# A change to a kernel

A Trainium2 kernel in raw Bass. Each change is traced through the code before it is run; then its result is given, and at the end why.

## The inputs

From the reference program:

~~~python
kernel_name = 'mk_gnn_ffn_d2_gnn_r16_b091b0'
~~~

The reference program's inputs, by name, type and shape:

~~~text
x: float32 [6250, 256]
src: int32 [100000]
dst: int32 [100000]
edge_type_16: int32 [100000]
edge_weight: float32 [100000]
edge_weight1: float32 [100000, 1]
L0_gnn_W: float32 [256, 256]
L0_gnn_b: float32 [256]
L0_ffn_attention_mask: float32 [8, 1, 1, 256]
L0_ffn_wr: float32 [256, 1]
L0_ffn_br: float32 [1]
L0_ffn_w1: float32 [256, 1024]
L0_ffn_b1: float32 [1024]
L0_ffn_w2: float32 [1024, 256]
L0_ffn_b2: float32 [256]
L1_gnn_weight: float32 [16, 256, 256]
L1_gnn_gate_weight: float32 [16, 256, 1]
L1_ffn_Wg: float32 [256, 8]
L1_ffn_bg: float32 [8]
L1_ffn_W1: float32 [8, 256, 1024]
L1_ffn_b1: float32 [8, 1024]
L1_ffn_W2: float32 [8, 1024, 256]
L1_ffn_b2: float32 [8, 256]
~~~

## The kernel

This version passes the check below. Parts that the changes do not touch are left out, as marked.

~~~python
from contextlib import ExitStack
import numpy as np
import concourse.bass as bass
from concourse import mybir
F32 = mybir.dt.float32
F16 = mybir.dt.float16
I32 = mybir.dt.int32
ALU = mybir.AluOpType
ACT = mybir.ActivationFunctionType
AX = mybir.AxisListType
P = 128
D = 256
KC = D // P
BANK = 512
NODES = 6250
WINDOWS = -(-NODES // P)
TILES = WINDOWS + WINDOWS % 2
ROWS = TILES * P
END = WINDOWS * P
EDGES = 100000
EDGE_TILES = -(-EDGES // P)
# ... lines 22 to 25 left out
EXPERTS = 8
TOP = 2
CHOSEN = NODES // 2 - 1
EPS = 1e-5
BATCH = 8
BATCHES = 4
RING = BATCHES * BATCH
STEPS = -(-(EDGE_TILES + WINDOWS - 1) // RING) * RING
STEP_CHUNKS = -(-(STEPS + 4) // P)
# ... lines 35 to 39 left out
NB = STEPS // BATCH
# ... lines 41 to 48 left out
TURNS = NB // 2
SLOTS = TURNS + LATE
SLOT = 5
COLS = 3
LOCAL = 1
SUBS = 2
TOKENS = SUBS * P
PLACE_TILES = (NODES * TOP + EXPERTS * (TOKENS - 1)) // TOKENS
PLACE_TILES += PLACE_TILES % 2
PLACES = PLACE_TILES * TOKENS
# ... lines 59 to 68 left out
GATHER_BYTES = 4 * RING * D + 2 * (64 + 4 * BATCH * P) + 4 * D
# ... lines 70 to 76 left out
class Core:
    def __init__(self, nc, ctx):
        self.nc, self.ctx = nc, ctx
        self.at = -(-nc.sbuf_base // 64) * 64
        self.arrived = [self.sem(f"arrived{k}") for k in range(BATCHES)]
# ... lines 82 to 89 left out
    def sb(self, name, shape, dt, at=None):
        size = int(np.prod(shape[1:])) * mybir.dt.size(dt)
        if at is None:
            at, self.at = self.at, self.at + -(-size // 64) * 64
        assert at + size <= self.nc.sbuf_usable_end, (name, at + size, self.nc.sbuf_usable_end)
        return self.nc.alloc_sbuf_tensor_at(name, shape, dt, offset=at, align_bytes=4)
    def work(self):
        return Work(self)
    def hold(self, eng, which, sem, value):
        eng.wait_ge(sem, value)
        eng.sem_inc(self.held[which], 1)
class Work:
    def __init__(self, core, at=None):
        self.core, self.at = core, core.at if at is None else at
    def sb(self, name, shape, dt):
        size = int(np.prod(shape[1:])) * mybir.dt.size(dt)
        t = self.core.sb(name, shape, dt, at=self.at)
        self.at += -(-size // 64) * 64
        return t
# ... lines 109 to 132 left out
def prelude(core, t, dram, free, spare, load):
# ... lines 134 to 136 left out
    before = w.sb("before_window", [WINDOWS - 1, EDGE_ROWS], F32)
# ... lines 138 to 150 left out
    count, prior, number, early = (w.sb(f"slot_{k}", [1, SLOTS], F32) for k in ("count", "prior", "number", "early"))
# ... lines 152 to 154 left out
    FIELDS = 3
    edges = spare.sb("step_edges", [P, STEP_CHUNKS * FIELDS * P], I32)
# ... lines 157 to 178 left out
    steps_to = t["step_cols"][:, :].rearrange("p (s f) -> p s f", f=COLS)
# ... lines 180 to 186 left out
    with nc.Block() as block:
# ... lines 188 to 223 left out
        def _(act):
# ... lines 225 to 236 left out
            def fields(r):
                k0, k1 = FILLS[r]
                act.wait_ge(turned, 4 + r)
                at = banks[:, 6:6 + k1 - k0, 0:FIELDS * P].rearrange("p k (f s) -> p k f s", s=P)
# ... lines 241 to 255 left out
        def _(pool):
# ... lines 257 to 264 left out
            for k in range(STEP_CHUNKS):
                pool.indirect_dma_start(
                    out=edges[:, k * FIELDS * P:(k + 1) * FIELDS * P], out_offset=None, in_=dram["edges"],
# ... lines 268 to 270 left out
        def _(dve):
# ... lines 272 to 339 left out
            chain(nc.vector.memset(last_f[0:1, WINDOWS - 1:WINDOWS], float(STEPS - 1)))
# ... lines 341 to 364 left out
            e = edges[:, :].rearrange("p (k f e) -> p k f e", f=FIELDS, e=P)
# ... lines 366 to 376 left out
            chain(nc.vector.tensor_tensor(number[:, :], count[:, :], prior[:, :], ALU.mult))
            chain(nc.vector.tensor_copy(slot[:, :, 0], number[:, :]))
            chain(nc.vector.tensor_scalar(prior[:, :], number[:, :], -1.0, 0.0, ALU.add, ALU.max))
            chain(nc.vector.tensor_scalar(prior[:, :], prior[:, :], float(TILES - 1), None, ALU.min))
            chain(nc.vector.tensor_copy(slot[:, :, 1], prior[:, :]))
            for column, behind in ((2, FLUSH), (3, 1), (4, 2)):
                chain(nc.vector.tensor_scalar(early[:, :], number[:, :], float(behind), float(TILES + FLUSH), ALU.is_le, ALU.mult))
                chain(nc.vector.tensor_tensor(prior[:, :], number[:, :], early[:, :], ALU.add))
                chain(nc.vector.tensor_scalar(prior[:, :], prior[:, :], float(-1 - behind), float(TILES - 1), ALU.add, ALU.min))
# ... lines 386 to 395 left out
            chain(nc.vector.tensor_scalar(step_at[:, :], step_at[:, :], RING - 1, None, ALU.bitwise_and))
# ... lines 397 to 407 left out
        def _(pe):
            def turn(n):
                if n in X_CUTS:
                    pe.wait_ge(x_loaded[X_CUTS.index(n)], 16)
# ... lines 412 to 429 left out
            def fields(r):
                k0, k1 = FILLS[r]
                e = edges[:, :].rearrange("p (k f e) -> p k f e", f=FIELDS, e=P)
                for k in range(k0, k1):
                    to = core.bank[6 + k - k0]
                    for f in range(FIELDS):
# ... lines 436 to 473 left out
class Pieces:
    kinds, count = 2, 16
    def __init__(self, core, name, w, cols, views, to, width):
        self.core, self.nc, self.views, self.to, self.width = core, core.nc, views, to, width
# ... lines 478 to 481 left out
    def load(self, sp, kind, n, b):
        view = self.views[kind]
        at = view[n:n + 1] if isinstance(n, int) else view[bass.ds(n, 1)]
        sp.dma_start(self.stage[b][:, :].rearrange("p (c d) -> p c d", c=view.shape[2]), at.rearrange("n p c d -> p (n c) d")).then_inc(self.came[b], 16)
    def store(self, sp, kind, n, b):
        self.core.hold(sp, "sp", self.lo_done, kind * self.count + n + 1)
        at = self.to[kind][n:n + 1] if isinstance(n, int) else self.to[kind][bass.ds(n, 1)]
        sp.dma_start(at.rearrange("n p d -> p (n d)"), self.halves[b][:, :]).then_inc(self.left[b], 16)
    def first(self, sp):
        for b in range(2):
            sp.sem_inc(self.left[b], 16)
            self.load(sp, 0, b, b)
    def finish(self, sp):
        for b in range(2):
            sp.wait_ge(self.left[b], 16 * (self.kinds * self.count // 2 + 1))
    def halve(self, dve, kind, n, b):
        width = self.width[kind]
        hi, lo = (self.halves[b][:, :].rearrange("p (c j d) -> p c j d", j=2, d=width)[:, :, j, :] for j in range(2))
        stage = self.stage[b][:, :].rearrange("p (c d) -> p c d", d=width)
        dve.wait_ge(self.came[b], (n - b) * 8 + 16)
        self.core.hold(dve, "dve", self.left[b], (n - b) * 8 + 16)
        self.nc.vector.tensor_scalar(hi, stage, W_SCALE, None, ALU.mult).then_inc(self.hi_done, 1)
        dve.wait_ge(self.hi_done, n + 1)
        self.nc.vector.scalar_tensor_tensor(out=lo, in0=stage, scalar=W_SCALE, in1=hi, op0=ALU.mult, op1=ALU.subtract).then_inc(self.lo_done, 1)
def gather(core, t, table, g, out, weights, pieces, follow, then=None, base=None):
# ... lines 507 to 512 stand in the diff
    cols = [w.sb(f"{name}_cols{b}", [P, BATCH * 2], F32) for b in range(PAIR)]
    hot = [w.sb(f"{name}_hot{b}", [P, BATCH * P], F32) for b in range(PAIR)]
    origin = base or w.sb(f"{name}_origin", [P, D], F32)
    arrived = core.arrived
    final = [(TILE_BATCHES - 1 + k) % BATCHES for k in range(2)]
    halves = [LAST_HALF, EDGE_TILES - (TILE_BATCHES - 1) * BATCH - LAST_HALF]
    tiles_of = [BATCH * (-(-(TILE_BATCHES - 1 - b) // BATCHES)) + (halves[final.index(b)] if b in final else 0) for b in range(BATCHES)]
    before = [g * 16 * n for n in tiles_of]
    tiles_in, ring_free = core.sems(f"{name}_tiles_in", f"{name}_ring_free")
    cols_done, hot_done, mm_done, bank_free, copied, zeroed = core.sems(*(
        f"{name}_{k}" for k in ("cols_done", "hot_done", "mm_done", "bank_free", "copied", "zeroed")))
    first, weight, where = ((0, 0, 1), (1, 1, 0))[g]
    sure = "the table is made on the chip from counts"
    core.copied = copied
    def slot_at(m, k, of):
        return t["slot"][0:1, bass.ds(m * SLOT + k, of)]
    def slot_number(eng, m):
        return eng.value_load(slot_at(m, 0, 1), min_val=0, max_val=WINDOWS)
    def slots(eng, step, m, tiles=False, known=None):
        n = slot_number(eng, m) if known is None else known
        with eng.If(n >= 1):
            begun = ()
            if tiles:
                _, begun = nc.values_load_multi_w_load_instructions(slot_at(m, 1, SLOT - 1), engines=[eng.engine], min_val=0, max_val=TILES - 1,
                                                                    skip_runtime_bounds_check_because=sure)
            step(eng, n, *begun)
    def late(eng, step, tiles=False):
        numbers = [slot_number(eng, TURNS + k) for k in range(LATE_FIRST)]
        more = eng.value_load(t["late"][0:1, 0:1], min_val=0, max_val=GROUP_SLOTS)
        for k in range(LATE_FIRST):
            slots(eng, step, TURNS + k, tiles, numbers[k])
        with eng.If(more >= 1):
            with eng.Fori(0, LATE_REST // GROUP_SLOTS) as i:
                any_ = eng.value_load(t["late"][0:1, bass.ds(i, 1)], min_val=0, max_val=GROUP_SLOTS)
                with eng.If(any_ >= 1):
                    with eng.Fori(0, GROUP_SLOTS) as k:
                        slots(eng, step, TURNS + LATE_FIRST + i * GROUP_SLOTS + k, tiles)
    with nc.Block() as block:
        @block.sync
        def _(sp):
# ... lines 553 to 559 left out
            def release(k):
                done = sp.value_load(t["freed"][0:1, bass.ds(k, 1)], min_val=0, max_val=STEPS - 1)
                sp.wait_ge(mm_done, done + 1 + RING)
                sp.sem_inc(ring_free, 1)
            assert TILE_BATCHES == TILE_BATCHES // BATCHES * BATCHES + AHEAD
# ... lines 565 to 568 left out
            def stretch(i, kind, ends):
                for k in range(PER * EACH):
                    q = PER * EACH * i + k
                    if ends and kind == pieces.kinds - 1 and k == PER * EACH - 1:
                        arrive_last()
                    else:
                        arrive(q + AHEAD, PER * EACH // BATCHES * i + (k + AHEAD) // BATCHES, (k + AHEAD) % BATCHES)
                    release(q)
                    if k % EACH == 0:
                        n, p = PER * i + k // EACH - kind * pieces.count, k // EACH
                        pieces.store(sp, kind, n, p % 2)
                        if not ends or p + 2 < PER:
                            pieces.load(sp, kind, n + 2, p % 2)
                        elif kind + 1 < pieces.kinds:
                            pieces.load(sp, kind + 1, p + 2 - PER, p % 2)
            for kind in range(pieces.kinds):
                turns = pieces.count // PER
                with sp.Fori(kind * turns, (kind + 1) * turns - 1) as i:
                    stretch(i, kind, False)
                stretch((kind + 1) * turns - 1, kind, True)
# ... lines 589 to 592 left out
        def _(pool):
            if not base:
                pool.memset(origin[:, :], 0.0).then_inc(zeroed, 1)
            for n in range(EDGE_TILES):
                at = n % RING * D
                group = n // BATCH
                into = arrived[group % BATCHES] if group < TILE_BATCHES - 1 else arrived[final[int(n % BATCH >= halves[0])]]
                if n >= RING and n % BATCH == 0:
                    pool.wait_ge(ring_free, n // BATCH - BATCHES + 1)
# ... lines 602 to 605 left out
        def _(dve):
            dve.sem_inc(hot_done, PAIR)
            if then:
                then.vector_first(dve)
            if follow:
                follow.vector_first(dve)
            def batch(m, b):
                c3 = cols[b][:, :].rearrange("p (s f) -> p s f", f=2)
                core.hold(dve, "dve", mm_done, m * BATCH + BATCH + RING - PAIR * BATCH)
                steps = t["step_cols"][:, bass.ds(m * BATCH * COLS, BATCH * COLS)].rearrange("p (s f) -> p s f", f=COLS)
# ... lines 616 to 622 left out
            for kind in range(pieces.kinds if pieces else 0):
                turns = pieces.count // 2
                with dve.Fori(kind * turns, (kind + 1) * turns) as i:
                    for k in range(2 * EACH):
                        batch(2 * EACH * i + k, k % PAIR)
                        if k % EACH == 1:
                            pieces.halve(dve, kind, 2 * i + k // EACH, k // EACH)
                        if k % 2:
                            slots(dve, follow.vector, EACH * i + k // 2, tiles=True)
            done = pieces.kinds * pieces.count * EACH if pieces else 0
            with dve.Fori(done // PAIR, NB // PAIR) as i:
                for b in range(PAIR):
                    batch(PAIR * i + b, b)
                if follow:
                    slots(dve, follow.vector, i, tiles=True)
            if follow:
                late(dve, follow.vector, tiles=True)
                follow.vector_last(dve, 0)
            if then:
                then.vector(dve)
            else:
                for k in range(1, follow.LAST):
                    follow.vector_last(dve, k)
        @block.tensor
        def _(pe):
            pe.sem_inc(mm_done, RING)
            for b in range(BANKS if base else 0):
# ... lines 650 to 658 stand in the diff
                    at = t["code"][0:1, bass.ds(m * CODE + MSG_AT, BATCH)]
                    _, slot_at = nc.values_load_multi_w_load_instructions(at, engines=[pe.engine], min_val=0, max_val=(RING - 1) * D,
                                                                            skip_runtime_bounds_check_because=sure)
                    pe.wait_ge(hot_done, m + 1 + PAIR)
                    pe.wait_ge(tiles_in, code[MSG_TILES] & 1023)
                    for k in range(BATCH):
                        if k % BANKS == 0:
                            pe.wait_ge(bank_free, (code[BATCH + k // BANKS] & 1023) + 1)
# ... lines 667 to 674 stand in the diff
                pe.wait_ge(bank_free, BANKS + WINDOWS)
                then.tensor(pe)
            else:
                follow.tensor_last(pe, 0)
        @block.scalar
        def _(act):
            def clear(b):
                nc.scalar.activation(core.bank[b][:, 0:D], origin[:, :], ACT.Copy).then_inc(bank_free, 1)
            def close(n):
                ps = core.psum[:, bass.ds((n % BANKS) * BANK, D)]
                last = act.value_load(t["last_step"][0:1, bass.ds(n, 1)], min_val=0, max_val=STEPS - 1)
                core.hold(act, "act", mm_done, last + 1 + RING)
                nc.scalar.activation(tile_of(out, n), ps, ACT.Copy).then_inc(copied, 1)
                core.hold(act, "act", copied, n + 1)
                nc.scalar.activation(ps, origin[:, :], ACT.Copy).then_inc(bank_free, 1)
            def close_from(k, m, start, end):
                with act.If(end - start >= k + 1):
                    n = act.value_load(t["closed"][0:1, bass.ds(m, 1)], min_val=0, max_val=WINDOWS - 1 - k)
                    close(n + k)
# ... lines 694 to 696 left out
            if follow:
                follow.scalar_first(act)
            for b in range(BANKS):
                clear(b)
            with act.Fori(0, TURNS) as i:
# ... lines 702 to 706 left out
                if follow:
                    slots(act, follow.scalar, i, tiles=True)
            act.wait_ge(copied, WINDOWS)
            if follow:
                late(act, follow.scalar, tiles=True)
                follow.scalar_last(act)
# ... lines 713 to 717 left out
        self.core, self.nc, self.xn = core, core.nc, xn
        sb = lambda k, cols: w.sb(f"{name}_{k}", [P, cols], F32)
# ... lines 720 to 755 left out
        self.core, self.nc, self.t, self.w1, self.w2, self.loaded = core, core.nc, t, w1, w2, loaded
        sb = lambda name, cols, dt: w.sb(f"f0_{name}", [P, cols], dt)
# ... lines 758 to 799 left out
        nc, t, hold = self.nc, self.t, self.core.hold
# ... lines 801 to 833 left out
class Score:
    def __init__(self, core, t, w, dram, logits, out):
        self.core, self.nc, self.t, self.logits, self.dram, self.out = core, core.nc, t, logits, dram, out
        self.xn, self.xT = (w.sb(f"sc_{k}", [P, D], F32) for k in ("xn", "xT"))
        self.row = w.sb("sc_row", [P, 2 * D], F16)
        self.wg = w.sb("sc_wg", [P, KC * EXPERTS], F32)
# ... lines 840 to 843 left out
    def vector_first(self, dve):
        for x in (self.xn[:, :], self.xT[:, :], self.row[:, :], self.psT[:, 0:D], self.psL[:, 0:EXPERTS], self.logits[:, WINDOWS * EXPERTS:]):
# ... lines 846 to 859 left out
    def logit(self, dve, n, before_last):
        dve.wait_ge(self.mm_done, n)
        self.nc.vector.tensor_tensor(tile_of(self.logits, before_last, EXPERTS), self.psL[:, 0:EXPERTS], self.t["bg"][:, :], ALU.add).then_inc(self.out_done, 1)
# ... lines 863 to 880 left out
        nc, hold = self.nc, self.core.hold
# ... lines 882 to 902 left out
    def score(self, pe, n):
        pe.wait_ge(self.xT_done, n)
        pe.wait_ge(self.out_done, n)
        for c in range(KC):
            last = pe.matmul(self.psL[:, 0:EXPERTS], self.xT[:, c * P:(c + 1) * P], self.wg[:, c * EXPERTS:(c + 1) * EXPERTS],
                             start=c == 0, stop=c == KC - 1)
        last.then_inc(self.mm_done, 1)
class Choose:
# ... lines 911 to 915 left out
        self.core, self.nc, self.t, self.depth, self.wrel, self.wgate, self.gate_stage, self.dram = core, core.nc, t, depth, wrel, wgate, gate_stage, dram
        self.u, self.hits, self.run = (w.sb(f"ch_{k}", [P, TILES], F32) for k in ("u", "hits", "run"))
# ... lines 918 to 941 left out
        chain = Chain(dve, self.link)
# ... lines 943 to 945 left out
        for half, whole in ((self.ones16, "ones"), (self.before16, "before")):
# ... lines 947 to 950 left out
    def vector(self, dve):
        nc, t, core = self.nc, self.t, self.core
        u, hits, ties, run, bad = self.u, self.hits, self.ties, self.run, self.bad
# ... lines 954 to 956 left out
        chain = Chain(dve, self.link, self.made)
# ... lines 958 to 975 left out
        for r, n in enumerate(self.DIGITS):
            shape = [P, n, TILES]
            at = reach[:, 0:n * TILES].rearrange("p (j n) -> p j n", n=TILES)
            chain(nc.vector.tensor_tensor(cand[:, 0:n], offset[r], bits[:, :].to_broadcast([P, n]), ALU.bitwise_or))
            chain(nc.vector.tensor_tensor(at, u[:, :].unsqueeze(1).to_broadcast(shape),
                                          cand[:, 0:n].bitcast(F32).unsqueeze(2).to_broadcast(shape), ALU.is_ge))
# ... lines 982 to 1013 left out
        t, core, ps = self.t, self.core, self.core.bank[0]
# ... lines 1015 to 1032 left out
def table1(core, t, dram, free, wrel, wgate, wrel_in):
# ... lines 1034 to 1051 left out
    def slots(eng, slot, first):
        first()
        with eng.Fori(0, WINDOWS // 2 - 1) as i:
            for b in range(2):
                slot(2 * i + 1 + b, 1 - b, 2)
        slot(WINDOWS - 2, 1, 1)
        slot(WINDOWS - 1, 0, 0)
    with nc.Block() as block:
        @block.sync
        def _(sp):
# ... lines 1062 to 1073 left out
            with sp.Fori(0, WINDOWS // 2) as i:
# ... lines 1075 to 1080 left out
        def _(dve):
# ... lines 1082 to 1200 left out
            with dve.Fori(0, groups // 2 - 1) as i:
# ... lines 1202 to 1210 left out
        def _(act):
# ... lines 1212 to 1245 left out
            slots(act, slot, first)
        @block.tensor
        def _(pe):
# ... lines 1249 to 1277 left out
                    turn(n + 1, 1 - b)
                for q in range(PAIRS):
                    relations(n, b, q)
                    if q == PAIRS // 2 - 1 and more:
                        logits(n + 1, 1 - b)
            def first():
                for q in range(PAIRS):
                    relations(0, 0, q)
                    if q == 3:
                        turn(1, 1)
                    if q == 5:
                        logits(1, 1)
            turn(0, 0)
            logits(0, 0)
            pe.wait_ge(wrel_in, 16)
            slots(pe, slot, first)
class Place:
    COLS = WINDOWS * EXPERTS
    PICKS = WINDOWS * TOP
    CYCLE = 16
    CYCLES = -(-WINDOWS // CYCLE)
    GROUPS = [range(n, min(n + GROUP, WINDOWS)) for n in range(0, WINDOWS, GROUP)]
    FIELDS = {"number": CYCLE, "index": EXPERTS, "off": PICKS, "within": COLS, "tile_no": PLACE_TILES, "cycle": CYCLES, "behind": 1}
    WIDTH = sum(FIELDS.values())
    @classmethod
    def constants(cls):
        p = np.arange(P)[:, None]
        node = np.arange(WINDOWS)[None, :] * P + p
        every = lambda a: np.broadcast_to(np.asarray(a, np.float32).reshape(1, -1), (P, np.size(a)))
        parts = {
            "number": np.arange(cls.CYCLE)[None, :] * P + p + 1, "index": every(np.arange(EXPERTS) - EXPERTS),
            "off": np.repeat(np.where(node < NODES, 0, P * P), TOP, axis=1),
            "within": every(np.tile(np.arange(WINDOWS) > 0, EXPERTS)), "tile_no": every(np.arange(PLACE_TILES) * TOKENS),
            "cycle": every(np.arange(cls.CYCLES) * cls.CYCLE * P), "behind": END + p + 1}
        return np.concatenate([np.asarray(parts[k], np.float32) for k in cls.FIELDS], axis=1)
    def __init__(self, core, t, keep, late, score, dram, load):
        self.core, self.nc, self.t, self.score, self.dram, self.load = core, core.nc, t, score, dram, load
        for name in ("ident16", "iota16", "ones16", "less16"):
            t[name] = keep.sb(name, [P, P], F16)
        table = keep.sb("pl_constants", [P, self.WIDTH], F32)
        self.table, at = table, 0
        self.const = {}
        for k, n in self.FIELDS.items():
            self.const[k], at = table[:, at:at + n], at + n
        self.equal, self.rest, self.run = (keep.sb(f"pl_{k}", [P, self.COLS], F32) for k in ("equal", "rest", "run"))
        self.hot = [keep.sb(f"pl_hot{k}", [P, self.COLS], F16) for k in range(TOP)]
        self.best, self.which = ([keep.sb(f"pl_{k}{i}", [P, WINDOWS], F32) for i in range(TOP)] for k in ("best", "which"))
        self.one = keep.sb("pl_one", [P, WINDOWS], F32)
        self.full, self.ends, self.start = (keep.sb(f"pl_{k}", [P, EXPERTS], F32) for k in ("full", "ends", "start"))
        self.full_i = keep.sb("pl_full_i", [P, EXPERTS], I32)
        self.pos, self.take, self.part_i = late.sb("pl_pos", [P, self.PICKS], F32), late.sb("pl_take", [P, self.PICKS], I32), late.sb("pl_part_i", [P, self.PICKS], I32)
        self.tile_pick, self.row_pick = (late.sb(f"pl_{k}", [P, self.PICKS], F16) for k in ("tile_pick", "row_pick"))
        pair = lambda k, cols: [late.sb(f"pl_{k}{b}", [P, cols], F16) for b in range(2)]
        self.hot_row, self.hot_tile, self.parts = pair("hot_row", GROUP * TOP * P), pair("hot_tile", GROUP * TOP * PLACE_COLS), pair("parts", GROUP * TOP * PLACE_COLS)
        self.over, self.owner = late.sb("pl_over", [1, PLACE_TILES * EXPERTS], F32), late.sb("pl_owner", [1, PLACE_TILES], F32)
        self.marks = late.sb("pl_marks", [P, self.CYCLES * PLACE_COLS], F32)
        self.node, self.none = (late.sb(f"pl_{k}", [P, PLACE_COLS], F32) for k in ("node", "none"))
# ... lines 1335 to 1346 left out
        chain = Chain(dve, self.link)
        for to, of in (("ident16", "ident"), ("iota16", "iota32"), ("ones16", "ones")):
# ... lines 1349 to 1352 left out
    def vector(self, dve):
        nc, t, const = self.nc, self.t, self.const
        chain = Chain(dve, self.link, self.made)
        by_tile = lambda x: x[:, :].rearrange("p (n e) -> p n e", e=EXPERTS)
        by_expert = lambda x: x[:, 0:self.COLS].rearrange("p (e n) -> p n e", e=EXPERTS)
        shape = [P, WINDOWS, EXPERTS]
        logits = t["logits"][:, 0:self.COLS].rearrange("p (n e) -> p n e", e=EXPERTS)
        index = const["index"].unsqueeze(1).to_broadcast(shape)
        equal, rest, run, best, which, hot = self.equal, self.rest, self.run, self.best, self.which, self.hot
# ... lines 1362 to 1365 left out
        for k, of in enumerate((logits, by_tile(rest))):
# ... lines 1367 to 1369 left out
            chain(nc.vector.tensor_tensor(by_tile(equal), of, best[k][:, :].unsqueeze(2).to_broadcast(shape), ALU.is_equal))
            chain(nc.vector.tensor_tensor(by_tile(equal), by_tile(equal), index, ALU.mult))
            chain(nc.vector.tensor_reduce(which[k][:, :], by_tile(equal), AX.X, ALU.min))
            chain(nc.vector.tensor_tensor(which[k][:, :], which[k][:, :], t["valid"][:, 0:WINDOWS], ALU.mult))
            chain(nc.vector.tensor_tensor(by_expert(hot[k]), index, which[k][:, :].unsqueeze(2).to_broadcast(shape), ALU.is_equal))
# ... lines 1375 to 1378 left out
        chain(nc.vector.tensor_tensor_scan(run[:, :], const["within"], self.psT[:, 0:self.COLS], 0.0, ALU.mult, ALU.add))
        count = run[:, :].rearrange("p (e n) -> p e n", e=EXPERTS)[:, :, WINDOWS - 1]
        chain(nc.vector.tensor_scalar(self.full[:, :], count, float(TOKENS - 1), None, ALU.add))
        chain(nc.vector.tensor_copy(self.full_i[:, :], self.full[:, :]))
        chain(nc.vector.tensor_scalar(self.full_i[:, :], self.full_i[:, :], ~(TOKENS - 1), None, ALU.bitwise_and))
        chain(nc.vector.tensor_copy(self.full[:, :], self.full_i[:, :]))
        chain(nc.vector.tensor_tensor_scan(self.ends[:, :], t["ones"][:, 0:EXPERTS], self.full[:, :], 0.0, ALU.mult, ALU.add))
        chain(nc.vector.tensor_tensor(self.start[:, :], self.ends[:, :], self.full[:, :], ALU.subtract))
        chain(nc.vector.tensor_tensor(run[:, :], run[:, :], self.psD[:, 0:self.COLS], ALU.add))
        chain(nc.vector.tensor_tensor(by_expert(run), by_expert(run), self.start[:, :].unsqueeze(1).to_broadcast(shape), ALU.add))
# ... lines 1389 to 1392 left out
        chain(nc.vector.tensor_tensor(both(self.pos[:, :]), facts[:, :, TOP:2 * TOP], both(const["off"]), ALU.add))
# ... lines 1394 to 1397 left out
        for g, tiles in enumerate(self.GROUPS):
# ... lines 1399 to 1401 left out
                dve.wait_ge(self.parts_done, g - 1)
            for hot_, width, pick, done in ((self.hot_tile[b], PLACE_COLS, self.tile_pick, self.tile_done), (self.hot_row[b], P, self.row_pick, self.row_done)):
                nc.vector.tensor_tensor(hot_[:, 0:n * width].rearrange("p (s q) -> p s q", q=width), t["iota16"][:, 0:width].unsqueeze(1).to_broadcast([P, n, width]),
                                        pick[:, first:first + n].unsqueeze(2).to_broadcast([P, n, width]), ALU.is_equal).then_inc(done, 1)
            if g == 0:
                dve.wait_ge(self.exped, 1)
                chain(nc.vector.tensor_scalar(best[0][:, :], self.one[:, :], 1.0, None, ALU.add))
                chain(nc.vector.reciprocal(facts[:, :, 0], best[0][:, :]))
                chain(nc.vector.tensor_tensor(facts[:, :, 1], facts[:, :, 0], self.one[:, :], ALU.mult))
                dve.sem_inc(self.facts_ready, 1)
        some = [1, PLACE_TILES, EXPERTS]
        over = self.over[:, :].rearrange("p (n e) -> p n e", e=EXPERTS)
        chain(nc.vector.tensor_tensor(over, self.ends[0:1, :].unsqueeze(1).to_broadcast(some), const["tile_no"][0:1, :].unsqueeze(2).to_broadcast(some), ALU.is_le))
        chain(nc.vector.tensor_reduce(self.owner[:, :], over, AX.X, ALU.add))
        chain(nc.vector.tensor_scalar(self.owner[:, :], self.owner[:, :], float(EXPERTS - 1), None, ALU.min))
        chain(nc.vector.tensor_copy(t["owner"][:, :], self.owner[:, :]))
        dve.wait_ge(self.mm_done, len(self.GROUPS))
        found, marks = (x[:, 0:self.CYCLES * PLACE_COLS].rearrange("p (g q) -> p g q", g=self.CYCLES) for x in (self.psN, self.marks))
        chain(nc.vector.scalar_tensor_tensor(out=marks, in0=found, scalar=0.0, in1=const["cycle"].unsqueeze(2).to_broadcast([P, self.CYCLES, PLACE_COLS]),
                                             op0=ALU.is_gt, op1=ALU.mult))
        chain(nc.vector.tensor_tensor(marks, marks, found, ALU.add))
        chain(nc.vector.tensor_reduce(self.node[:, :], self.marks[:, :].rearrange("p (g q) -> p q g", g=self.CYCLES), AX.X, ALU.add))
        chain(nc.vector.tensor_scalar(self.none[:, :], self.node[:, :], 0.0, const["behind"], ALU.is_le, ALU.mult))
        chain(nc.vector.tensor_scalar(self.node[:, :], self.node[:, :], -1.0, None, ALU.add))
        chain(nc.vector.tensor_tensor(self.none[:, :], self.none[:, :], self.node[:, :], ALU.add))
        chain(nc.vector.tensor_scalar(self.node[:, :], self.node[:, :], 0.0, None, ALU.max))
        chain(nc.vector.tensor_copy(t["node_at"][:, :], self.node[:, :]))
        chain(nc.vector.tensor_copy(t["node_to"][:, :], self.none[:, :]))
    def scalar(self, act):
        nc, t = self.nc, self.t
        act.wait_ge(self.exp_ready, 1)
        nc.scalar.activation(self.one[:, :], self.best[1][:, :], ACT.Exp).then_inc(self.exped, 1)
        for g, tiles in enumerate(self.GROUPS):
            b = g % 2
            if g >= 2:
                act.wait_ge(self.mm_done, g - 1)
            act.wait_ge(self.tile_done, g + 1)
            for k, n in enumerate(tiles):
                cut = slice(k * TOP * PLACE_COLS, (k + 1) * TOP * PLACE_COLS)
                last = nc.scalar.activation(self.parts[b][:, cut], self.hot_tile[b][:, cut], ACT.Copy, scale=self.const["number"][:, n % self.CYCLE:n % self.CYCLE + 1])
            last.then_inc(self.parts_done, 1)
            if g == 0:
                act.wait_ge(self.facts_ready, 1)
                at = self.dram["rows"].rearrange("(n p) d -> p n d", p=P)[:, :, D:ROW]
                act.dma_start(at, t["facts"][:, :].rearrange("p (n f) -> p n f", f=FACTS)).then_inc(self.facts_stored, 16)
        act.wait_ge(self.facts_stored, 16)
    def tensor(self, pe):
        t = self.t
        self.score.tensor_last(pe, 0)
        for k in range(TOP):
            pe.wait_ge(self.hot_ready, k + 1)
            pe.matmul(self.psD[:, 0:self.COLS], t["less16"][:, :], self.hot[k][:, :], start=k == 0, stop=k == TOP - 1)
            last = pe.matmul(self.psT[:, 0:self.COLS], t["ones16"][:, :], self.hot[k][:, :], start=k == 0, stop=k == TOP - 1)
        last.then_inc(self.summed, 1)
        for g, tiles in enumerate(self.GROUPS):
            b = g % 2
            pe.wait_ge(self.row_done, g + 1)
            pe.wait_ge(self.parts_done, g + 1)
            for s in range(len(tiles) * TOP):
                n, k = tiles[0] + s // TOP, s % TOP
                to = n // self.CYCLE
                last = pe.matmul(self.psN[:, to * PLACE_COLS:(to + 1) * PLACE_COLS], self.hot_row[b][:, s * P:(s + 1) * P],
                                 self.parts[b][:, s * PLACE_COLS:(s + 1) * PLACE_COLS],
                                 start=n % self.CYCLE == 0 and k == 0, stop=k == TOP - 1 and (n == WINDOWS - 1 or n % self.CYCLE == self.CYCLE - 1))
            last.then_inc(self.mm_done, 1)
def experts(core, t, dram, free, w1, w2, b1, b2, out):
    nc = core.nc
    w = Work(core, free)
    pair = lambda name, cols, dt: [w.sb(f"ex_{name}{b}", [P, cols], dt) for b in range(2)]
    AHEAD = 4
    xin = [w.sb(f"ex_xin{b}", [P, SUBS * ROW], F32) for b in range(AHEAD)]
    idx, to = ([w.sb(f"ex_{k}{b}", [P, SUBS], I32) for b in range(AHEAD)] for k in ("idx", "to"))
    mine = [w.sb(f"ex_mine{b}", [P, SUBS * TOP], F32) for b in range(AHEAD)]
    share = [w.sb(f"ex_share{b}", [P, SUBS], F32) for b in range(AHEAD)]
    none = w.sb("ex_none", [P, D], F32)
    warm = w.sb("ex_warm", [P, 1], F32)
    place_no = w.sb("ex_place_no", [P, PLACE_COLS], F32)
    xT = pair("xT", 2 * KC * TOKENS, F16)
    g, ghi, glo = w.sb("ex_g", [P, HC * TOKENS], F32), w.sb("ex_ghi", [P, HC * TOKENS], F16), w.sb("ex_glo", [P, HC * TOKENS], F16)
    sum_, whole, y = pair("sum", D, F32), pair("whole", D, F32), pair("y", SUBS * D, F32)
    idx_done, turned, xT_done, up_done, gelu_done, ghi_done, glo_done, down_done, sum_done, whole_done, y_done, to_done, numbered, mine_done, share_done, added, y_free, none_made = core.sems(*(
        f"ex_{k}" for k in ("idx_done", "turned", "xT_done", "up_done", "gelu_done", "ghi_done", "glo_done", "down_done", "sum_done", "whole_done", "y_done",
                            "to_done", "numbered", "mine_done", "share_done", "added", "y_free", "none_made")))
    x_in = [core.sem(f"ex_x_in{b}") for b in range(AHEAD)]
    psT, psH, psY = core.bank[0:2], core.bank[2:6], core.bank[6:8]
    BANKS = len(psH)
    DEPTH = 2
    N = PLACE_TILES
    def slots(eng, slot):
        with eng.Fori(0, N // AHEAD - 1) as i:
            for b in range(AHEAD):
                slot(AHEAD * i + b, b, N)
        for n in range(N - AHEAD, N):
            slot(n, n % AHEAD, N - n)
    def owner(eng, n):
        at = t["owner"][0:1, n:n + 1] if isinstance(n, int) else t["owner"][0:1, bass.ds(n, 1)]
        return eng.value_load(at, min_val=0, max_val=EXPERTS - 1)
    with nc.Block() as block:
        @block.gpsimd
        def _(pool):
            def column(x, n, s):
                return x[:, n * SUBS + s:n * SUBS + s + 1]
            def fetch_first(n):
                for s in range(SUBS):
                    pool.indirect_dma_start(out=xin[n][:, s * ROW:(s + 1) * ROW], out_offset=None, in_=dram["rows"],
                                            in_offset=bass.IndirectOffsetOnAxis(ap=column(t["node_at"], n, s), axis=0)).then_inc(x_in[n], 16)
                pool.sem_inc(idx_done, 1)
            def fetch(n, b):
                core.hold(pool, "pool", turned, n + 1)
                core.hold(pool, "pool", share_done, n + 1)
                pool.tensor_copy(idx[b][:, :], t["node_at"][:, n * SUBS:(n + 1) * SUBS] if isinstance(n, int) else
                                 t["node_at"][:, bass.ds(n * SUBS, SUBS)]).then_inc(idx_done, 1)
                core.hold(pool, "pool", idx_done, n + 1)
                for s in range(SUBS):
                    pool.indirect_dma_start(out=xin[b][:, s * ROW:(s + 1) * ROW], out_offset=None, in_=dram["rows"],
                                            in_offset=bass.IndirectOffsetOnAxis(ap=idx[b][:, s:s + 1], axis=0)).then_inc(x_in[b], 16)
            def add(n, b):
                pool.tensor_copy(to[b][:, :], t["node_to"][:, n * SUBS:(n + 1) * SUBS] if isinstance(n, int) else
                                 t["node_to"][:, bass.ds(n * SUBS, SUBS)]).then_inc(to_done, 1)
                core.hold(pool, "pool", added, 16 * (SUBS * n + 1))
                pool.sem_inc(y_free, 1)
# ... lines 1523 to 1530 stand in the diff
            pool.iota(place_no[:, :], pattern=[[P, PLACE_COLS]], base=0, channel_multiplier=1,
                      allow_small_or_imprecise_dtypes=True).then_inc(numbered, 1)
            fetch_first(1)
            pool.memset(none[:, :], 0.0).then_inc(none_made, 1)
            pool.wait_ge(none_made, 1)
            pool.dma_start(out[END:END + P], none[:, :]).then_inc(added, 16)
            pool.sem_inc(y_free, 1)
            for n in range(2, AHEAD):
                fetch_first(n)
            with pool.Fori(0, N // AHEAD - 1) as i:
                for b in range(AHEAD):
                    fetch(AHEAD * i + AHEAD + b, b)
                    add(AHEAD * i + b, b)
            for b in range(AHEAD):
                add(N - AHEAD + b, b)
            pool.wait_ge(added, 16 * (SUBS * N + 1))
        @block.vector
        def _(dve):
            dve.sem_inc(glo_done, 1)
            dve.sem_inc(ghi_done, 1)
            dve.sem_inc(sum_done, SUBS * DEPTH)
            dve.sem_inc(y_done, SUBS * AHEAD)
            dve.sem_inc(share_done, AHEAD)
            dve.wait_ge(numbered, 1)
            def split(n):
                dve.wait_ge(gelu_done, BANKS * (n + 2))
                core.hold(dve, "dve", down_done, SUBS * (n + 1))
                nc.vector.tensor_scalar(ghi[:, :], g[:, :], H_SCALE, None, ALU.mult).then_inc(ghi_done, 1)
# ... lines 1559 to 1561 left out
            def shares(n, b):
                facts = xin[b][:, :].rearrange("p (s d) -> p s d", d=ROW)[:, :, D:ROW]
                both = lambda x: x[:, :].rearrange("p (s k) -> p s k", k=TOP)
                here = place_no[:, n * SUBS:(n + 1) * SUBS] if isinstance(n, int) else place_no[:, bass.ds(n * SUBS, SUBS)]
                dve.wait_ge(turned, n + 1 + AHEAD)
                dve.wait_ge(y_done, SUBS * (n + 1))
                nc.vector.tensor_tensor(both(mine[b]), facts[:, :, TOP:2 * TOP], here.unsqueeze(2).to_broadcast([P, SUBS, TOP]),
# ... lines 1569 to 1578 left out
            def part(n, b, some, bias):
                for s in some:
                    core.hold(dve, "dve", down_done, SUBS * (n + 1) + s + 1)
                    nc.vector.scalar_tensor_tensor(out=sum_[s][:, :], in0=psY[s][:, 0:D], scalar=1.0 / (H_SCALE * W_SCALE), in1=bias,
                                                   op0=ALU.mult, op1=ALU.add).then_inc(sum_done, 1)
                for s in some:
                    dve.wait_ge(sum_done, SUBS * (n + DEPTH) + s + 1)
# ... lines 1586 to 1589 left out
                for s in some:
                    dve.wait_ge(whole_done, SUBS * n + s + 1)
                    nc.vector.tensor_scalar(y[b % 2][:, s * D:(s + 1) * D], whole[s][:, :], share[b][:, s:s + 1], None, ALU.mult).then_inc(y_done, 1)
            def slot(n, b, left):
# ... lines 1594 to 1596 left out
                result(n, b, [range(SUBS)] if left > 1 else [(s,) for s in range(SUBS)])
# ... lines 1598 to 1600 left out
            slots(dve, slot)
        @block.scalar
        def _(act):
# ... lines 1604 to 1609 left out
            def gelu(n, banks=range(BANKS)):
# ... lines 1611 to 1613 left out
                for j in banks:
                    core.hold(act, "act", up_done, BANKS * (n + DEPTH) + j + 1)
                    for c in (2 * j, 2 * j + 1):
                        last = nc.scalar.activation(g[:, c * TOKENS:(c + 1) * TOKENS], psH[j][:, (c % 2) * TOKENS:(c % 2 + 1) * TOKENS],
# ... lines 1618 to 1630 left out
            slots(act, slot)
        @block.tensor
        def _(pe):
            pe.sem_inc(turned, AHEAD)
            pe.sem_inc(up_done, BANKS * DEPTH)
            pe.sem_inc(down_done, SUBS)
            def turn(n, b):
                pe.wait_ge(xT_done, n + 1)
                pe.wait_ge(x_in[b], 16 * SUBS * ((n - b) // AHEAD + 1) if isinstance(n, int) else (n - b) * (16 * SUBS // AHEAD) + 16 * SUBS)
                ps = psT[b % 2][:, :].bitcast(F16)
                for s in range(SUBS):
                    for c in range(2 * KC):
                        last = pe.transpose(ps[:, c * TOKENS + s * P:c * TOKENS + (s + 1) * P],
                                            xin[b][:, s * ROW + c * P // 2:s * ROW + (c + 1) * P // 2].bitcast(F16), t["ident16"][:, :])
                last.then_inc(turned, 1)
            def up(n, b, banks=range(BANKS)):
                e = owner(pe, n)
                pe.wait_ge(xT_done, n + 1 + DEPTH)
                for j in banks:
                    pe.wait_ge(gelu_done, BANKS * n + j + 1)
                    for c in (2 * j, 2 * j + 1):
                        out = psH[j][:, (c % 2) * TOKENS:(c % 2 + 1) * TOKENS]
                        for k in range(KC):
                            at = (k * HC + c) * 2 * P
                            whi, wlo = (w1[:, bass.ds(e * KC * H * 2 + (at + h * P), P)] for h in range(2))
                            hi, lo = (xT[b % 2][:, (h * KC + k) * TOKENS:(h * KC + k + 1) * TOKENS] for h in range(2))
# ... lines 1657 to 1660 left out
            def down(n, order):
                e = owner(pe, n)
                pe.wait_ge(y_done, SUBS * (n + AHEAD))
                pe.wait_ge(glo_done, n + 2)
                for c, s in order:
                    at = e * HC * D * 2 + c * 2 * D
                    both, whi = w2[:, bass.ds(at, 2 * D)], w2[:, bass.ds(at, D)]
                    hi, lo = (x[:, c * TOKENS + s * P:c * TOKENS + (s + 1) * P] for x in (ghi, glo))
# ... lines 1669 to 1674 left out
            chunks, halves = range(HC), range(SUBS)
# ... lines 1676 to 1687 left out
            slots(pe, slot)
# ... lines 1689 to 1691 left out
        for to, view in ((w1, dram["w1_halves"]), (w2, dram["w2_halves"])):
# ... lines 1693 to 1697 left out
    core.experts_loads = 2 * PARTS + 2
def program(nc, dram, out):
    with ExitStack() as ctx:
        core = Core(nc, ctx)
        t = {}
        for name, shape, dt in (
            ("ident", [P, P], F32), ("before", [P, P], F32), ("ones", [P, P], F32),
            ("iota32", [P, P], F32), ("part", [P, STEP_CHUNKS], F32), ("valid", [P, TILES], F32),
            ("b0", [P, D], F32), ("wr", [P, D], F32), ("b2_0", [P, D], F32), ("br", [P, 1], F32), ("bg", [P, EXPERTS], F32),
            ("b1_0", [P, HC], F32), ("stats", [P, TILES * 6], F32),
            ("mean", [P, TILES], F32), ("rstd", [P, TILES], F32), ("router", [P, TILES], F32), ("chosen", [P, TILES], F32),
            ("facts", [P, TILES * FACTS], F32), ("owner", [1, PLACE_TILES], I32),
            ("node_at", [P, PLACE_COLS], I32), ("node_to", [P, PLACE_COLS], I32), ("logits", [P, TILES * EXPERTS], F32),
# ... lines 1711 to 1714 left out
        for name, shape, dt in (
            ("acc", [P, TILES * D], F32), ("side", [P, TILES * D], F32),
            ("idx1", [P, EDGE_ROWS], I32), ("step_cols", [P, STEP_COLS * COLS], F32), ("code", [1, NB * CODE], I32), ("freed", [1, TILE_BATCHES], I32),
# ... lines 1718 to 1733 left out
        own = [dram["wrel"][:, c * P:(c + 1) * P, :].unsqueeze(2) for c in range(KC)]
        pieces = Pieces(core, "rel", w, D, own, [dram["wrel_halves"][c * RELS:(c + 1) * RELS] for c in range(KC)], [D] * KC)
        after = w.at
# ... lines 1737 to 1745 left out
        w1 = w.sb("w1_1", [P, EXPERTS * KC * H * 2], F16)
        w2 = w.sb("w2_1", [P, EXPERTS * HC * D * 2], F16)
        b1 = w.sb("b1_1", [P, EXPERTS * HC], F32)
        b2 = w.sb("b2_1", [P, EXPERTS * D], F32)
# ... lines 1750 to 1752 left out
        pieces = Pieces(core, "piece", w, H, [dram["w1_1"].rearrange("e (k p) h -> (e k) p h", p=P).unsqueeze(2),
                                              dram["w2_1"].rearrange("e (k c p) d -> (e k) p c d", p=P, c=parts)],
                        [dram["w1_halves"], dram["w2_halves"]], [P, D])
        follow = Score(core, t, w, dram, t["logits"], out)
        late = Work(core, w.at)
        keep = Work(core, w.at + GATHER_BYTES)
        placed = Place(core, t, keep, late, follow, dram, lambda sp: load_experts(core, sp, dram, w1, w2, b1, b2))
        gather(core, t, dram["table1"], 1, t["side"], w.at, pieces, follow, placed)
        experts(core, t, dram, experts_at, w1, w2, b1, b2, out)
def kernel(x, src, dst, edge_type_16, edge_weight, edge_weight1, L0_gnn_W, L0_gnn_b, L0_ffn_attention_mask, L0_ffn_wr, L0_ffn_br,
# ... lines 1763 to 1766 left out
    def edge_tiles(a, fill):
        a = np.asarray(a).reshape(-1)[::-1]
        return np.pad(a, (0, EDGE_ROWS * P - EDGES), constant_values=fill).reshape(EDGE_ROWS, P)
    f = np.asarray
    far = NODES - 1 - WINDOWS * P
    dst_tiles = edge_tiles(dst, far)
    edges = np.concatenate([edge_tiles(edge_weight, 0).view(np.int32), dst_tiles, edge_tiles(edge_weight1, 0).view(np.int32)], axis=1)
    node = np.arange(TILES)[None, :] * P + np.arange(P)[:, None]
    arrays = {
        "x": np.pad(f(x)[::-1], ((0, ROWS - NODES), (0, 0))),
        "edges": edges, "src_cols": edge_tiles(src, 0).T, "type_cols": edge_tiles(edge_type_16, 0).T, "dst_last": dst_tiles[:, P - 1].reshape(1, EDGE_ROWS),
        "ident": np.eye(P, dtype=np.float32), "before": np.triu(np.ones((P, P), np.float32), 1),
        "valid": (node < NODES).astype(np.float32), "place_table": Place.constants(),
        "w0T": f(L0_gnn_W).T, "b0": f(L0_gnn_b).reshape(1, D),
        "wr": f(L0_ffn_wr).reshape(1, D), "br": f(L0_ffn_br).reshape(1, 1),
        "w1_0": f(L0_ffn_w1), "b1_0": f(L0_ffn_b1).reshape(HC, P).T, "w2_0": f(L0_ffn_w2), "b2_0": f(L0_ffn_b2).reshape(1, D),
        "wrel": f(L1_gnn_weight), "wgate": f(L1_gnn_gate_weight).reshape(RELS, D).T,
        "wg": f(L1_ffn_Wg), "bg": f(L1_ffn_bg).reshape(1, EXPERTS),
        "w1_1": f(L1_ffn_W1), "b1_1": f(L1_ffn_b1).reshape(EXPERTS * HC, P).T,
        "w2_1": f(L1_ffn_W2), "b2_1": f(L1_ffn_b2).reshape(1, EXPERTS * D),
    }
    arrays = {k: np.ascontiguousarray(v) for k, v in arrays.items()}
    nc = _bacc.Bacc("TRN2", target_bir_lowering=False, num_devices=1)
    dram = {k: nc.dram_tensor(f"in_{k}", v.shape, mybir.dt.from_np(v.dtype), kind="ExternalInput").ap() for k, v in arrays.items()}
    dram["table0"] = nc.dram_tensor("table0", (WINDOWS * P, D), F32, kind="Internal").ap()
    dram["table1"] = nc.dram_tensor("table1", (WINDOWS * P * RELS, D), F32, kind="Internal").ap()
    dram["rows"] = nc.dram_tensor("rows", (ROWS, ROW), F32, kind="Internal").ap()
    dram["wrel_halves"] = nc.dram_tensor("wrel_halves", (KC * RELS, P, 2 * D), F16, kind="Internal").ap()
    for k in ("w1_halves", "w2_halves"):
        dram[k] = nc.dram_tensor(k, (EXPERTS * KC, P, 2 * H), F16, kind="Internal").ap()
    out = nc.dram_tensor("out", (END + P, D), F32, kind="ExternalOutput").ap()
    program(nc, dram, out)
    r = _run(nc, [{f"in_{k}": v for k, v in arrays.items()}], core_ids=[0])
    return r.results[0]["out"][:NODES][::-1]
~~~

## The check

Each version is built for the chip and then run in the instruction-level simulator with its race detector on. The run must end, and the outputs must be finite and agree with the reference within bounds. A version can fail by a data race, a semaphore race, a deadlock, NaN or inf, wrong values, a read of memory that it has not written, or a refusal by the build. The simulator fills memory that was never written with NaN and refuses most reads of bytes that still belong to an earlier tile.

## Change 1, to the kernel above

~~~diff
--- before.py
+++ after.py
@@ -507,6 +507,7 @@
     nc = core.nc
     w = Work(core, weights)
     name = f"g{g}"
+    rounds = STEPS // RING
     msg = w.sb(f"{name}_msg", [P, RING * D], F32)
     PAIR, AHEAD = 2, 2
     EACH, PER = 3, BATCHES
@@ -650,9 +651,9 @@
                 pe.matmul(core.bank[b][:, 0:D], t["ident"][:, :], base[:, :], start=True, stop=True).then_inc(zeroed, 1)
             if follow:
                 follow.tensor_first(pe)
-            with pe.Fori(0, TURNS) as i:
-                for b in range(PAIR):
-                    m = PAIR * i + b
+            with pe.Fori(0, rounds) as i:
+                for b in range(BATCHES):
+                    m = BATCHES * i + b
                     at = t["code"][0:1, bass.ds(m * CODE, MSG_TILES + 1)]
                     _, code = nc.values_load_multi_w_load_instructions(at, engines=[pe.engine], min_val=0, max_val=BANKS * BANK,
                                                                          skip_runtime_bounds_check_because=sure)
@@ -667,8 +668,8 @@
                         ps = core.psum[:, bass.ds(code[k], D)]
                         pe.matmul(ps, hot[b % PAIR][:, k * P:(k + 1) * P], msg[:, bass.ds(slot_at[k], D)],
                                   start=False, stop=False, skip_group_check=True).then_inc(mm_done, 1)
-                if follow:
-                    slots(pe, follow.tensor, i)
+                    if follow and b % 2:
+                        slots(pe, follow.tensor, 2 * i + b // 2)
             if follow:
                 late(pe, follow.tensor)
             if then:
@@ -1523,8 +1524,6 @@
                 core.hold(pool, "pool", to_done, n + 1)
                 core.hold(pool, "pool", y_done, SUBS * (n + 1 + AHEAD))
                 for s in range(SUBS):
-                    if s:
-                        core.hold(pool, "pool", added, 16 * (SUBS * n + s + 1))
                     pool.indirect_dma_start(out=out, out_offset=bass.IndirectOffsetOnAxis(ap=to[b][:, s:s + 1], axis=0),
                                             in_=y[b % 2][:, s * D:(s + 1) * D], in_offset=None, compute_op=ALU.add).then_inc(added, 16)
             fetch_first(0)
~~~

### Trace

1. The hunks, in order.
 (a) `rounds = STEPS // RING`: a new Python integer in `gather`; no memory.
 (b) TensorE loop of `gather`: `pe.Fori(0, TURNS)` with `PAIR` batches becomes `pe.Fori(0, rounds)` with `BATCHES` batches. It touches `m`, `t["code"]`, `hot`, `msg`, and the waits on `hot_done`, `tiles_in` and `bank_free`.
 (c) `slots(pe, follow.tensor, i)` moves inside the batch loop, under `if follow and b % 2`, with index `2 * i + b // 2`.
 (d) In `add` of `experts`, the hold on `added` between the scatters of s=0 and s=1 goes. It touches DRAM `out`, semaphore `added`, `held["pool"]`, `to[b]` and `y[b % 2]`.

2. Numbers for (a). EDGE_TILES = ceil(100000/128) = 782 and WINDOWS = ceil(6250/128) = 49. RING = 4 * 8 = 32. 782 + 48 = 830, rounded up to a multiple of 32, gives STEPS = 832. So rounds = 26, NB = 832 / 8 = 104, TURNS = 52. Does the new nest cover the same batches? 26 * 4 = 104 and 52 * 2 = 104. No batch is lost, and STEPS is a multiple of RING by its definition, so there is no remainder.

3. Batch index in (b). First trip i=0: m = 0, 1, 2, 3. Middle trip i=13: m = 52..55. Last trip i=25: m = 100..103. The load `m * CODE` ends in batch 103 of a `[1, NB * CODE]` table, so it is inside. Does `hot[b % PAIR]` still name the buffer VectorE filled? VectorE writes with `batch(PAIR * i + b, b)` or `batch(2 * EACH * i + k, k % PAIR)`, so the buffer is m's parity. On TensorE 4i is even, so b % 2 is m % 2: m=2 uses hot[0], m=3 uses hot[1]. The buffers agree.

4. The waits inside the batch. `pe.wait_ge(hot_done, m + 1 + PAIR)`: `hot_done` starts at 2, so m=0 waits 3, m=53 waits 56 and m=103 waits 106, the same as before for each m. `tiles_in` and `bank_free` thresholds come from `code`, which depends on m only. Each matmul still increments `mm_done` once; RING + 832 at the end is unchanged. VectorE's hold `m * BATCH + BATCH + RING - PAIR * BATCH` and the scalar `last + 1 + RING` therefore meet the same counts.

5. The moved slot call. Could a slot turn run twice, be skipped, or come earlier than its batches? With i=0: b=1 gives 0, after m=0,1; b=3 gives 1, after m=2,3. With i=13: 26 and 27. With i=25: 50 and 51, after m=101 and m=103. Before, turn j followed batches 2j and 2j+1. The instruction order on TensorE is identical, so no wait cycle with `follow.vector` or `follow.scalar` is introduced. The inner assignment to `slot_at` is local to the tensor function, while `slots` uses the outer function of that name. The body has four copies of the register loads instead of two; each copy's values die at its matmuls, and the printed lines show no limit that is met.

6. Counts in (d). `added` starts with 16 from the `none` store to `out[END:END + P]`. At n=0 the hold waits 16 * 1; two scatters add 32. At n=1 it waits 48, at n=27 it waits 880, and the final `16 * (SUBS * N + 1)` follows all. PLACE_TILES = (12500 + 8 * 255) // 256 = 56, already even, so the last wait is 16 * 113 = 1808. Two DMAs now share `added` in flight, but every remaining wait asks for the full sum issued so far, so no partial count satisfies it. No semaphore fault and no hang follow.

7. Sources in (d). `y[b % 2]` for both halves is covered by `y_done` at `SUBS * (n + 1 + AHEAD)`, held before the loop. `to[b]` is rewritten four tiles later; the hold of n+3 waits for the scatters of n+2 and all earlier ones. Both reads are safe.

8. Destinations in (d). Can the s=0 and s=1 scatters of one tile name the same row of `out`? Both use `compute_op=ALU.add`. For real tokens: a tile belongs to one expert, because `full_i` rounds each expert up to 256 places, and a node takes an expert at most once, so real rows differ.

9. Empty places remain. In `Place.vector`, an empty place has `node` = 0, so `none` = 1 * `behind` = END + p + 1. Then `node` becomes -1 and the sum is END + p. The row depends on the partition only, not on the column. Column n*2 and column n*2+1 therefore both hold END + p at partition p wherever both are empty.

10. Do such pairs exist? There are 12500 picks in 56 tiles of 256 = 14336 places, so 1836 places are empty. The filled tiles number at most 56; with eight roughly average remainders about 53 are used, and the tiles after the last expert's end are wholly empty. Also any expert whose remainder in its last tile is under 128 leaves s=1 wholly empty and part of s=0 empty: those partitions clash on END + p. Avoiding every clash would need last tiles at least half full for all experts: 1836 empty over eight is above 128 on average, and any tile with more than 128 empty places must share a partition. If every used last tile had at most 128 empty, the total would be at most 1024, leaving 812 places in wholly empty tiles. A clash is certain by pigeonhole.

11. What orders the two accumulates? Before, `core.hold(pool, "pool", added, 16 * (SUBS * n + s + 1))` waited for s=0's full completion. Nothing remains between them but issue order on the Pool queue. The Trainium skill's page DMA: Bandwidth & Descriptors states that two DMAs on one queue are not ordered and that an accumulate reads its destination and writes it later, with overlapping additions lost unless the earlier semaphore is awaited. The spare rows END..END+127 lie outside `[:NODES]`, so returned values would not suffer; the accesses are still unordered read-modify-writes of the same DRAM bytes.

12. Weighing: the TensorE regrouping is exact in order and counts. The removed hold leaves same-row accumulates in flight together on every input with these sizes, though their values are discarded. A detector working on real rows, or on the whole of `out`, would report it. The forecast is a data race on DRAM `out`; the remaining doubt is whether the detector treats scatters on one queue as ordered.

Verdict before the run: it fails with a data race (chance of passing: 17 in 100).

### Result

The version failed with a data race.

~~~text
RaceCondition: Single-core race (core 0)
READ(out) without proper synchronization with prior op WRITE(out) that updates ex_added to 352, but this READ only waited on ex_added >= 336. Both are SDMA packets (numbered per (queue, engine) ring, over the whole run, in the order their producers registered them): prior is packet #1622 on SWDGE queue 0 (qPoolDynamic) engine 7; current is packet #1623 on SWDGE queue 0 (qPoolDynamic) engine 7: same ring (engine 7), but no packet from #1622 up to (not including) #1623 carries DMB, and a bit on the later packet itself orders nothing before it. Remedy: DMB on the earlier packet (or one between th [cut]
Prior Instruction I-18824 :  PL DMACopy out=[dt.float32@out_set:[[256, 6400], [1, 256]]] in=[dt.float32@ex_y0_18638_set:[[512, 128], [1, 256]], dt.int32@ex_to2_18616_set:[[2, 128], [1, 1]], R[Pool_last_index_18822]] queue=qPoolDynamic mode=Copy oob_is_err=True cce_op=AluOpType.add single_packet=False ant_dge_precooked=False  update:S[ex_added]+=16
Current Instruction I-18827 :  PL DMACopy out=[dt.float32@out_set:[[256, 6400], [1, 256]]] in=[dt.float32@ex_y0_18638_set+256:[[512, 128], [1, 256]], dt.int32@ex_to2_18616_set+1:[[2, 128], [1, 1]], R[Pool_last_index_18825]] queue=qPoolDynamic mode=Copy oob_is_err=True cce_op=AluOpType.add single_packet=False ant_dge_precooked=False  update:S[ex_added]+=16
~~~

## Why change 1 failed

Another version passed the same check. Against the failing version:

~~~diff
--- before.py
+++ after.py
@@ -1298,7 +1298,7 @@
     CYCLE = 16
     CYCLES = -(-WINDOWS // CYCLE)
     GROUPS = [range(n, min(n + GROUP, WINDOWS)) for n in range(0, WINDOWS, GROUP)]
-    FIELDS = {"number": CYCLE, "index": EXPERTS, "off": PICKS, "within": COLS, "tile_no": PLACE_TILES, "cycle": CYCLES, "behind": 1}
+    FIELDS = {"number": CYCLE, "index": EXPERTS, "off": PICKS, "within": COLS, "tile_no": PLACE_TILES, "cycle": CYCLES, "behind": SUBS}
     WIDTH = sum(FIELDS.values())
     @classmethod
     def constants(cls):
@@ -1309,7 +1309,7 @@
             "number": np.arange(cls.CYCLE)[None, :] * P + p + 1, "index": every(np.arange(EXPERTS) - EXPERTS),
             "off": np.repeat(np.where(node < NODES, 0, P * P), TOP, axis=1),
             "within": every(np.tile(np.arange(WINDOWS) > 0, EXPERTS)), "tile_no": every(np.arange(PLACE_TILES) * TOKENS),
-            "cycle": every(np.arange(cls.CYCLES) * cls.CYCLE * P), "behind": END + p + 1}
+            "cycle": every(np.arange(cls.CYCLES) * cls.CYCLE * P), "behind": END + np.arange(SUBS)[None, :] * P + p + 1}
         return np.concatenate([np.asarray(parts[k], np.float32) for k in cls.FIELDS], axis=1)
     def __init__(self, core, t, keep, late, score, dram, load):
         self.core, self.nc, self.t, self.score, self.dram, self.load = core, core.nc, t, score, dram, load
@@ -1422,7 +1422,9 @@
                                              op0=ALU.is_gt, op1=ALU.mult))
         chain(nc.vector.tensor_tensor(marks, marks, found, ALU.add))
         chain(nc.vector.tensor_reduce(self.node[:, :], self.marks[:, :].rearrange("p (g q) -> p q g", g=self.CYCLES), AX.X, ALU.add))
-        chain(nc.vector.tensor_scalar(self.none[:, :], self.node[:, :], 0.0, const["behind"], ALU.is_le, ALU.mult))
+        of_sub = lambda x: x[:, :].rearrange("p (n s) -> p n s", s=SUBS)
+        chain(nc.vector.scalar_tensor_tensor(out=of_sub(self.none), in0=of_sub(self.node), scalar=0.0,
+                                             in1=const["behind"].unsqueeze(1).to_broadcast([P, PLACE_TILES, SUBS]), op0=ALU.is_le, op1=ALU.mult))
         chain(nc.vector.tensor_scalar(self.node[:, :], self.node[:, :], -1.0, None, ALU.add))
         chain(nc.vector.tensor_tensor(self.none[:, :], self.none[:, :], self.node[:, :], ALU.add))
         chain(nc.vector.tensor_scalar(self.node[:, :], self.node[:, :], 0.0, None, ALU.max))
@@ -1474,7 +1476,7 @@
     idx, to = ([w.sb(f"ex_{k}{b}", [P, SUBS], I32) for b in range(AHEAD)] for k in ("idx", "to"))
     mine = [w.sb(f"ex_mine{b}", [P, SUBS * TOP], F32) for b in range(AHEAD)]
     share = [w.sb(f"ex_share{b}", [P, SUBS], F32) for b in range(AHEAD)]
-    none = w.sb("ex_none", [P, D], F32)
+    none = w.sb("ex_none", [P, SUBS * D], F32)
     warm = w.sb("ex_warm", [P, 1], F32)
     place_no = w.sb("ex_place_no", [P, PLACE_COLS], F32)
     xT = pair("xT", 2 * KC * TOKENS, F16)
@@ -1532,7 +1534,7 @@
             fetch_first(1)
             pool.memset(none[:, :], 0.0).then_inc(none_made, 1)
             pool.wait_ge(none_made, 1)
-            pool.dma_start(out[END:END + P], none[:, :]).then_inc(added, 16)
+            pool.dma_start(out[END:END + TOKENS].rearrange("(s p) d -> p s d", p=P), none[:, :].rearrange("p (s d) -> p s d", d=D)).then_inc(added, 16)
             pool.sem_inc(y_free, 1)
             for n in range(2, AHEAD):
                 fetch_first(n)
@@ -1793,7 +1795,7 @@
     dram["wrel_halves"] = nc.dram_tensor("wrel_halves", (KC * RELS, P, 2 * D), F16, kind="Internal").ap()
     for k in ("w1_halves", "w2_halves"):
         dram[k] = nc.dram_tensor(k, (EXPERTS * KC, P, 2 * H), F16, kind="Internal").ap()
-    out = nc.dram_tensor("out", (END + P, D), F32, kind="ExternalOutput").ap()
+    out = nc.dram_tensor("out", (END + TOKENS, D), F32, kind="ExternalOutput").ap()
     program(nc, dram, out)
     r = _run(nc, [{f"in_{k}": v for k, v in arrays.items()}], core_ids=[0])
     return r.results[0]["out"][:NODES][::-1]
~~~

The removed lines `if s:` / `core.hold(pool, "pool", added, 16 * (SUBS * n + s + 1))` made the s=1 scatter of a tile wait for the s=0 scatter. `added` starts at 16 and gains 32 a tile, so the message's wait of 336 is `16 * (SUBS * n + 1)` at n=10. The s=0 scatter raises it to 352 and nothing waits for 352 before s=1. `ex_to2` and `ex_y0` agree: b = 10 % 4 = 2 and b % 2 = 0.

The scatters share rows because `none` of an empty place is END + p in either column. The message names no row; likely tile 10 is an expert's last tile with some partition empty in both halves.

The message states the rule: two packets on one ring, no DMB between, no wait. The Trainium skill's DMA page agrees that an accumulate must wait for the earlier one's semaphore.

The repair gives each sub-tile its own spare rows (`END + np.arange(SUBS)[None, :] * P + p + 1`), applied per column, and widens `out` and the zero store. Rows become distinct, which cures the conflict with the hold still absent. On a chip an addition may be lost, but only in rows from 6272 on, which `[:NODES]` cuts off; the returned result would not be harmed (not run).

The trace in hindsight. Steps 9 to 11 decided it: both columns name END + p, 1836 places are empty, at most 1024 can hide in used tiles without a clash, so otherwise at least 812 would fall in wholly empty tiles, which clash. Step 10's "about 53 are used" is an estimate that the pigeonhole count does not need. Step 7 does not trace the rewriting of `y`; VectorE's wait on `y_free` is not among the printed lines. The result settles step 12's doubt: scatters on one queue count as unordered. That the report comes at n=10, not at n=0, suggests the checker goes by actual rows. The passing version keeps the TensorE regrouping, which supports steps 2 to 5.

To carry over. When a wait between two accumulating scatters is removed, compare their destination rows, including the spare rows given to empty places: issue on one Pool queue does not order them, even where the sums are later discarded.
